# Tidying of the layer-norm helpers' signatures and of the scratch-buffer naming in the carry phase

A Trainium2 kernel in raw Bass, reviewed for correctness before it was run.

## The reference

~~~python
import numpy as np
import jax
import jax.numpy as jnp
def _softmax(x, axis=-1):
    return jax.nn.softmax(x, axis=axis)
def _gelu(x):
    return jax.nn.gelu(x, approximate=True)
def _silu(x):
    return jax.nn.silu(x)
def _sigmoid(x):
    return jax.nn.sigmoid(x)
def _layernorm(x, axis=-1, eps=1e-05):
    m = jnp.mean(x, axis=axis, keepdims=True)
    v = jnp.var(x, axis=axis, keepdims=True)
    return (x - m) / jnp.sqrt(v + eps)
def _scatter_add(tgt, idx, src, axis=0):
    return tgt.at[idx].add(src)
def _segment_sum(src, seg, n):
    return jax.ops.segment_sum(src, seg, n)
kernel_name = 'mk_gnn_preln_d4_gnn_r8_69f7ee'
def setup_inputs(seed: int=0):
    np.random.seed(seed)
    _w = jnp.asarray
    def _rec_inputs():
        import jax
        import jax.numpy as jnp
        _gk = jax.random.key(seed)
        x = -0.0006008 + 1.001 * jax.random.normal(jax.random.fold_in(_gk, 1), (12500, 64), jnp.float32)
        src = jax.random.randint(jax.random.fold_in(_gk, 2), (200000,), 0, 12500, jnp.int32)
        dst = jax.random.randint(jax.random.fold_in(_gk, 3), (200000,), 0, 12500, jnp.int32)
        _o = jnp.argsort(dst, stable=True)
        src = src[_o]
        dst = dst[_o]
        edge_attr_16 = -5.3897e-05 + 0.999841 * jax.random.normal(jax.random.fold_in(_gk, 12), (200000, 16), jnp.float32)
        edge_type_8 = jax.random.randint(jax.random.fold_in(_gk, 14), (200000,), 0, 8, jnp.int32)
        edge_weight = jax.random.uniform(jax.random.fold_in(_gk, 15), (200000,), jnp.float32, 0.0, 1)
        edge_weight1 = jax.random.uniform(jax.random.fold_in(_gk, 16), (200000, 1), jnp.float32, 0.0, 1)
        node_type_4 = jax.random.randint(jax.random.fold_in(_gk, 17), (12500,), 0, 4, jnp.int32)
        return (x, src, dst, edge_attr_16, edge_type_8, edge_weight, edge_weight1, node_type_4)
    x, src, dst, edge_attr_16, edge_type_8, edge_weight, edge_weight1, node_type_4 = _rec_inputs()
    def _L0_gnn_setup():
        import jax, jax.numpy as jnp
        import numpy as np
        N, E = (5000, 80000)
        IN, H, HS = (64, 4, 16)
        NT, ET = (4, 8)
        def typed_linear(x, W, types):
            out = jnp.zeros((x.shape[0], W.shape[-1]), x.dtype)
            for t in range(W.shape[0]):
                out = out + jnp.where((types == t)[:, None], x @ W[t], 0.0)
            return out
        def typed_head_linear(z, W, types):
            out = jnp.zeros_like(z)
            for t in range(W.shape[1]):
                out = out + jnp.where((types == t)[:, None, None], jnp.einsum('ehd,hdo->eho', z, W[:, t]), 0.0)
            return out
        key = jax.random.key(seed)
        ks = jax.random.split(key, 12)
        x = jax.random.normal(ks[0], (N, IN), jnp.float32)
        ntype = jax.random.randint(ks[1], (N,), 0, NT)
        etype = jax.random.randint(ks[2], (E,), 0, ET)
        src = jax.random.randint(ks[3], (E,), 0, N)
        dst = jax.random.randint(ks[4], (E,), 0, N)
        s_in = 1.0 / np.sqrt(IN).astype(np.float32)
        s_hs = 1.0 / np.sqrt(HS).astype(np.float32)
        s_m = 1.0 / np.sqrt(H * HS).astype(np.float32)
        Wk = jax.random.normal(ks[5], (NT, IN, H * HS), jnp.float32) * s_in
        Wq = jax.random.normal(ks[6], (NT, IN, H * HS), jnp.float32) * s_in
        Wv = jax.random.normal(ks[7], (NT, IN, H * HS), jnp.float32) * s_in
        Wa = jax.random.normal(ks[8], (NT, H * HS, H * HS), jnp.float32) * s_m
        rel_att = jax.random.normal(ks[9], (H, ET, HS, HS), jnp.float32) * s_hs
        rel_msg = jax.random.normal(ks[10], (H, ET, HS, HS), jnp.float32) * s_hs
        rel_pri = jnp.ones((H, ET), jnp.float32)
        return {'x': x, 'ntype': ntype, 'etype': etype, 'src': src, 'dst': dst, 'Wk': Wk, 'Wq': Wq, 'Wv': Wv, 'Wa': Wa, 'rel_att': rel_att, 'rel_msg': rel_msg, 'rel_pri': rel_pri}
    _L0_gnn_all = _L0_gnn_setup()
    _L0_gnn_in = {k: v for k, v in _L0_gnn_all.items() if k in ('Wk', 'Wq', 'Wv', 'Wa', 'rel_att', 'rel_msg', 'rel_pri')}
    del _L0_gnn_all
    def _L1_gnn_setup():
        import jax, jax.numpy as jnp
        import numpy as np
        N_NODES = 6250
        N_EDGES = 100000
        IN_DIM = 64
        OUT_DIM = 64
        NEG_SLOPE = 0.01
        def _forward(v, pre_w, Wa, att_w, Wg, gate_w, src, dst):
            N = v.shape[0]
            z = v @ Wa
            z_src = z[src]
            z_dst = z[dst]
            e = jnp.concatenate([pre_w * z_src, z_dst], axis=1) @ att_w
            e = jax.nn.leaky_relu(e, NEG_SLOPE)[:, 0]
            e_max = jax.ops.segment_max(e, dst, num_segments=N)
            e_max = jnp.where(jnp.isfinite(e_max), e_max, 0.0)
            ex = jnp.exp(e - e_max[dst])
            denom = jax.ops.segment_sum(ex, dst, num_segments=N)
            alpha = ex / jnp.maximum(denom[dst], 1e-30)
            h = jax.ops.segment_sum(alpha[:, None] * z_src, dst, num_segments=N)
            pw = pre_w * v[src]
            gate_proj = pw @ Wg
            deg = jax.ops.segment_sum(jnp.ones((src.shape[0],), v.dtype), dst, num_segments=N)
            max_feat = jax.ops.segment_max(gate_proj, dst, num_segments=N)
            max_feat = jnp.where(deg[:, None] > 0, max_feat, 0.0)
            mean_feat = jax.ops.segment_sum(pw, dst, num_segments=N) / jnp.maximum(deg, 1.0)[:, None]
            g_comb = jnp.concatenate([v, max_feat, mean_feat], axis=1)
            g_val = jax.nn.sigmoid(g_comb @ gate_w)
            return g_val * h
        key = jax.random.key(seed)
        ks = jax.random.split(key, 8)
        gain = np.sqrt(2.0)
        def xavier(k, shape):
            fan_in, fan_out = (shape[0], shape[1])
            std = gain * np.sqrt(2.0 / (fan_in + fan_out))
            return jax.random.normal(k, shape, dtype=jnp.float32) * std
        return {'v': jax.random.normal(ks[0], (N_NODES, IN_DIM), dtype=jnp.float32), 'pre_w': jax.random.uniform(ks[1], (N_EDGES, 1), dtype=jnp.float32), 'Wa': xavier(ks[2], (IN_DIM, OUT_DIM)), 'att_w': xavier(ks[3], (2 * OUT_DIM, 1)), 'Wg': xavier(ks[4], (IN_DIM, OUT_DIM)), 'gate_w': xavier(ks[5], (2 * IN_DIM + OUT_DIM, 1)), 'src': jax.random.randint(ks[6], (N_EDGES,), 0, N_NODES, dtype=jnp.int32), 'dst': jax.random.randint(ks[7], (N_EDGES,), 0, N_NODES, dtype=jnp.int32)}
    _L1_gnn_all = _L1_gnn_setup()
    _L1_gnn_in = {k: v for k, v in _L1_gnn_all.items() if k in ('Wa', 'att_w', 'Wg', 'gate_w')}
    del _L1_gnn_all
    def _L2_gnn_setup():
        import jax, jax.numpy as jnp
        import numpy as np
        import math
        N = 12500
        E = 800000
        F_IN = 64
        F_OUT = 64
        ORDER = 4
        key = jax.random.key(seed)
        k1, k2, k3, k4, k5 = jax.random.split(key, 5)
        x = jax.random.normal(k1, (N, F_IN), dtype=jnp.float32)
        rows = jax.random.randint(k2, (E,), 0, N)
        cols = jax.random.randint(k3, (E,), 0, N)
        vals = jax.random.uniform(k4, (E,), dtype=jnp.float32)
        coeff = jax.random.normal(k5, (F_OUT, ORDER), dtype=jnp.float32)
        return {'x': x, 'rows': rows, 'cols': cols, 'vals': vals, 'coeff': coeff, 'ind': 0}
    _L2_gnn_all = _L2_gnn_setup()
    _L2_gnn_in = {k: v for k, v in _L2_gnn_all.items() if k in ('coeff',)}
    del _L2_gnn_all
    def _L3_gnn_setup():
        import jax, jax.numpy as jnp
        import numpy as np
        N, E, D, ED, H, O = (12500, 200000, 64, 16, 64, 64)
        key = jax.random.key(seed)
        ks = jax.random.split(key, 8)
        fan_in = 2 * D + ED
        s = 1.0 / np.sqrt(fan_in)
        return {'x': jax.random.normal(ks[0], (N, D), dtype=jnp.float32), 'edge_attr': jax.random.normal(ks[1], (E, ED), dtype=jnp.float32), 'edge_index': jax.random.randint(ks[2], (2, E), 0, N, dtype=jnp.int32), 'W1': jax.random.normal(ks[3], (fan_in, H), dtype=jnp.float32) * s, 'b1': jnp.zeros((H,), dtype=jnp.float32), 'W2': jax.random.normal(ks[4], (2 * H + ED, H), dtype=jnp.float32) * s, 'b2': jnp.zeros((H,), dtype=jnp.float32), 'W3': jax.random.normal(ks[5], (2 * H + ED, O), dtype=jnp.float32) * s, 'b3': jnp.zeros((O,), dtype=jnp.float32)}
    _L3_gnn_all = _L3_gnn_setup()
    _L3_gnn_in = {k: v for k, v in _L3_gnn_all.items() if k in ('W1', 'b1', 'W2', 'b2', 'W3', 'b3')}
    del _L3_gnn_all
    return {'x': x, 'src': src, 'dst': dst, 'edge_attr_16': edge_attr_16, 'edge_type_8': edge_type_8, 'edge_weight': edge_weight, 'edge_weight1': edge_weight1, 'node_type_4': node_type_4, 'L0_gnn_Wk': _L0_gnn_in['Wk'], 'L0_gnn_Wq': _L0_gnn_in['Wq'], 'L0_gnn_Wv': _L0_gnn_in['Wv'], 'L0_gnn_Wa': _L0_gnn_in['Wa'], 'L0_gnn_rel_att': _L0_gnn_in['rel_att'], 'L0_gnn_rel_msg': _L0_gnn_in['rel_msg'], 'L0_gnn_rel_pri': _L0_gnn_in['rel_pri'], 'L1_gnn_Wa': _L1_gnn_in['Wa'], 'L1_gnn_att_w': _L1_gnn_in['att_w'], 'L1_gnn_Wg': _L1_gnn_in['Wg'], 'L1_gnn_gate_w': _L1_gnn_in['gate_w'], 'L2_gnn_coeff': _L2_gnn_in['coeff'], 'L3_gnn_W1': _L3_gnn_in['W1'], 'L3_gnn_b1': _L3_gnn_in['b1'], 'L3_gnn_W2': _L3_gnn_in['W2'], 'L3_gnn_b2': _L3_gnn_in['b2'], 'L3_gnn_W3': _L3_gnn_in['W3'], 'L3_gnn_b3': _L3_gnn_in['b3']}
def reference(x, src, dst, edge_attr_16, edge_type_8, edge_weight, edge_weight1, node_type_4, L0_gnn_Wk, L0_gnn_Wq, L0_gnn_Wv, L0_gnn_Wa, L0_gnn_rel_att, L0_gnn_rel_msg, L0_gnn_rel_pri, L1_gnn_Wa, L1_gnn_att_w, L1_gnn_Wg, L1_gnn_gate_w, L2_gnn_coeff, L3_gnn_W1, L3_gnn_b1, L3_gnn_W2, L3_gnn_b2, L3_gnn_W3, L3_gnn_b3):
    import jax
    import jax.numpy as jnp
    def _L0_gnn_ref(x, ntype, etype, src, dst, Wk, Wq, Wv, Wa, rel_att, rel_msg, rel_pri):
        import jax, jax.numpy as jnp
        import numpy as np
        N, E = (5000, 80000)
        IN, H, HS = (64, 4, 16)
        NT, ET = (4, 8)
        def typed_linear(x, W, types):
            out = jnp.zeros((x.shape[0], W.shape[-1]), x.dtype)
            for t in range(W.shape[0]):
                out = out + jnp.where((types == t)[:, None], x @ W[t], 0.0)
            return out
        def typed_head_linear(z, W, types):
            out = jnp.zeros_like(z)
            for t in range(W.shape[1]):
                out = out + jnp.where((types == t)[:, None, None], jnp.einsum('ehd,hdo->eho', z, W[:, t]), 0.0)
            return out
        n = x.shape[0]
        h_heads, hs = (rel_att.shape[0], rel_att.shape[-1])
        sqrt_d = jnp.asarray(np.sqrt(hs), x.dtype)
        k = typed_linear(x, Wk, ntype).reshape(n, h_heads, hs)
        q = typed_linear(x, Wq, ntype).reshape(n, h_heads, hs)
        v = typed_linear(x, Wv, ntype).reshape(n, h_heads, hs)
        ke, qe, ve = (k[src], q[dst], v[src])
        kw = typed_head_linear(ke, rel_att, etype)
        qw = typed_head_linear(qe, rel_att, etype)
        a = (kw * qw).sum(-1) * rel_pri[:, etype].T / sqrt_d
        m = typed_head_linear(ve, rel_msg, etype)
        amax = jax.ops.segment_max(a, dst, num_segments=n)
        ex = jnp.exp(a - amax[dst])
        denom = jax.ops.segment_sum(ex, dst, num_segments=n)
        alpha = ex / denom[dst]
        h = jax.ops.segment_sum(m * alpha[:, :, None], dst, num_segments=n)
        h = h.reshape(n, h_heads * hs)
        return typed_linear(h, Wa, ntype)
    def _L1_gnn_ref(v, pre_w, Wa, att_w, Wg, gate_w, src, dst):
        import jax, jax.numpy as jnp
        import numpy as np
        N_NODES = 6250
        N_EDGES = 100000
        IN_DIM = 64
        OUT_DIM = 64
        NEG_SLOPE = 0.01
        def _forward(v, pre_w, Wa, att_w, Wg, gate_w, src, dst):
            N = v.shape[0]
            z = v @ Wa
            z_src = z[src]
            z_dst = z[dst]
            e = jnp.concatenate([pre_w * z_src, z_dst], axis=1) @ att_w
            e = jax.nn.leaky_relu(e, NEG_SLOPE)[:, 0]
            e_max = jax.ops.segment_max(e, dst, num_segments=N)
            e_max = jnp.where(jnp.isfinite(e_max), e_max, 0.0)
            ex = jnp.exp(e - e_max[dst])
            denom = jax.ops.segment_sum(ex, dst, num_segments=N)
            alpha = ex / jnp.maximum(denom[dst], 1e-30)
            h = jax.ops.segment_sum(alpha[:, None] * z_src, dst, num_segments=N)
            pw = pre_w * v[src]
            gate_proj = pw @ Wg
            deg = jax.ops.segment_sum(jnp.ones((src.shape[0],), v.dtype), dst, num_segments=N)
            max_feat = jax.ops.segment_max(gate_proj, dst, num_segments=N)
            max_feat = jnp.where(deg[:, None] > 0, max_feat, 0.0)
            mean_feat = jax.ops.segment_sum(pw, dst, num_segments=N) / jnp.maximum(deg, 1.0)[:, None]
            g_comb = jnp.concatenate([v, max_feat, mean_feat], axis=1)
            g_val = jax.nn.sigmoid(g_comb @ gate_w)
            return g_val * h
        return _forward(v, pre_w, Wa, att_w, Wg, gate_w, src, dst)
    def _L2_gnn_ref(x, rows, cols, vals, coeff, ind):
        import jax, jax.numpy as jnp
        import numpy as np
        import math
        N = 12500
        E = 800000
        F_IN = 64
        F_OUT = 64
        ORDER = 4
        order = coeff.shape[1]
        exps = jnp.asarray([float(math.factorial(i)) for i in range(order)], dtype=x.dtype)
        xs = x.sum(axis=1)
        g = xs[cols]
        data = vals[:, None] ** exps[None, :] * g[:, None]
        U = jax.ops.segment_sum(data, rows, num_segments=x.shape[0])
        return U @ coeff.T
    def _L3_gnn_ref(x, edge_attr, edge_index, W1, b1, W2, b2, W3, b3):
        import jax, jax.numpy as jnp
        import numpy as np
        N, E, D, ED, H, O = (12500, 200000, 64, 16, 64, 64)
        src = edge_index[0]
        dst = edge_index[1]
        n_nodes = x.shape[0]
        def conv(h, W, b):
            m = jnp.concatenate([h[dst], h[src], edge_attr], axis=1) @ W + b
            return jax.ops.segment_sum(m, dst, num_segments=n_nodes)
        h = jax.nn.relu(conv(x, W1, b1))
        h = jax.nn.relu(conv(h, W2, b2))
        return conv(h, W3, b3)
    edge_index = jnp.stack([src, dst])
    h = jnp.maximum(_layernorm(x, axis=-1), 0.0)
    x = x + _L0_gnn_ref(h, node_type_4, edge_type_8, src, dst, L0_gnn_Wk, L0_gnn_Wq, L0_gnn_Wv, L0_gnn_Wa, L0_gnn_rel_att, L0_gnn_rel_msg, L0_gnn_rel_pri)
    h = jnp.maximum(_layernorm(x, axis=-1), 0.0)
    x = x + _L1_gnn_ref(h, edge_weight1, L1_gnn_Wa, L1_gnn_att_w, L1_gnn_Wg, L1_gnn_gate_w, src, dst)
    h = jnp.maximum(_layernorm(x, axis=-1), 0.0)
    x = x + _L2_gnn_ref(h, src, dst, edge_weight, L2_gnn_coeff, 0)
    h = jnp.maximum(_layernorm(x, axis=-1), 0.0)
    x = x + _L3_gnn_ref(h, edge_attr_16, edge_index, L3_gnn_W1, L3_gnn_b1, L3_gnn_W2, L3_gnn_b2, L3_gnn_W3, L3_gnn_b3)
    return x
_drawn_inputs = setup_inputs
def setup_inputs(seed=0):
    import zlib
    import numpy as np
    out = dict(_drawn_inputs(seed))
    spreads = {'L0_gnn_rel_pri': (1.0, 0.6),
     'L3_gnn_b1': (0.0, 0.1),
     'L3_gnn_b2': (0.0, 0.597),
     'L3_gnn_b3': (0.0, 2.0)}
    factors = {'x': 8.0,
     'edge_weight1': 200.0,
     'L0_gnn_Wk': 8.0,
     'L0_gnn_Wq': 8.0,
     'L0_gnn_Wv': 8.0,
     'L0_gnn_Wa': 8.0,
     'L0_gnn_rel_att': 8.0,
     'L0_gnn_rel_msg': 8.0,
     'L1_gnn_Wa': 200.0,
     'L1_gnn_att_w': 200.0,
     'L1_gnn_Wg': 64.0,
     'L1_gnn_gate_w': 41.905}
    for name, (base, spread) in spreads.items():
        noise = np.random.default_rng([zlib.crc32(name.encode()), seed]).standard_normal(out[name].shape)
        drawn = base * np.exp(spread * noise) if base else spread * noise
        out[name] = jnp.asarray(drawn.astype(out[name].dtype))
    for name, factor in factors.items():
        out[name] = (out[name] * factor).astype(out[name].dtype)
    return out
~~~

## The kernel before

This version passed the check below.

Parts that the change does not touch are left out, as marked.

~~~python
from contextlib import ExitStack
import numpy as np
import concourse.bass as bass
from concourse import mybir
ALU = mybir.AluOpType
ACT = mybir.ActivationFunctionType
AX = mybir.AxisListType.X
F32 = mybir.dt.float32
BF16 = mybir.dt.bfloat16
I32 = mybir.dt.int32
U32 = mybir.dt.uint32
P = 128
N = 12500
E = 200000
D = 64
H = 4
HS = D // H
NT = 4
ET = 8
ED = 16
T = -(-N // P)
NP = T * P
FULL = N // P
REST = N - FULL * P
C = 46
J = -(-E // (P * C)) * C
NC = J // C
EP = P * J
LAST = E - (P - 1) * J
assert NC % 2 == 0 and 0 < LAST < J and T % 2 == 0
PAIRS = NC // 2
CS = C // 2
SPAIRS = J // CS // 2
GRP = 14
assert T % GRP == 0
BIG = 1e30
EPS = 1e-5
# ... lines 38 to 41 left out
ARENA = 25600
# ... lines 43 to 48 left out
CARRIER = {}
# ... lines 50 to 60 left out
def alloc(nc, ctx):
    g = Gnn()
    def sb(name, shape, dt=F32):
        return ctx.enter_context(nc.sbuf_tensor(name, shape, dt))
    def dram(name, shape, dt=F32):
        return nc.dram_tensor(name, shape, dt, kind="Internal").ap()
# ... lines 67 to 98 left out
    def new_pool_sem(name):
        made.append(ctx.enter_context(nc.semaphore(f"pool{len(made)}_{name}")))
# ... lines 101 to 117 left out
def new_sem(nc, ctx, name):
    handle = ctx.enter_context(nc.semaphore(name))
# ... lines 120 to 130 left out
LAYER = []
# ... lines 132 to 154 left out
def load_phase(nc, ctx, g, a):
# ... lines 156 to 178 left out
    with nc.psum_tensor("ld_att", [P, ET, D], F32) as ps_att, \
            nc.psum_tensor("ld_b", [P, ET, D], F32) as ps_b, \
            nc.psum_tensor("ld_w", [P, 512], F32) as ps_w, nc.Block() as block:
# ... lines 182 to 233 left out
        def _(act):
# ... lines 235 to 239 left out
            zero(g.s_start[0:EP, :].rearrange("(p j) a -> p (j a)", p=P), zeros[:, 0:J])
            for rows, width in ((g.rows0, R0), (g.rows1, R1), (g.rows3, R3), (g.rows3b, D)):
                zero(rows[EP:EP + P, :], zeros[:, 0:width])
                zero(rows[EP + P:EP + P + 1, :], zeros[0:1, 0:width])
            act.wait_ge(s_zero, 16 * n_zero[0])
        @block.gpsimd
        def _(pool):
            pool.memset(g.ident[:, :], 0.0).then_inc(s_const, 1)
            pool.iota(iota_i, pattern=[[1, P]], base=0, channel_multiplier=0).then_inc(s_const, 1)
            pool.wait_ge(s_const, 2)
            pool.affine_select(out=g.ident[:, :], in_=g.ident[:, :], compare_op=ALU.not_equal, fill=1.0,
                               base=0, pattern=[[-1, P]], channel_multiplier=1).then_inc(s_const, 1)
        @block.vector
        def _(dve):
# ... lines 254 to 273 left out
            dve.wait_ge(s_v, 2)
            v.tensor_scalar(g.pen[:, :], g.keep[:, :], 1.0, BIG, ALU.subtract, ALU.mult)
            v.tensor_reduce(g.small[:, 0, 0:1], g.keep[:, :], AX, ALU.min).then_inc(s_v, 1)
            dve.wait_ge(s_const, 2)
# ... lines 278 to 294 left out
            dve.wait_ge(s_v, 8)
            v.tensor_scalar(g.penT[:, :], g.allT[:, :], 1.0, BIG, ALU.subtract, ALU.mult)
            for k in range(NT):
                v.tensor_scalar(g.onehot_type[:, :, k], ps_w[:, 384:384 + T], float(k), None, ALU.is_equal)
# ... lines 299 to 308 left out
        @block.tensor
        def _(pe):
            pe.wait_ge(s_const, 3)
            pe.wait_ge(s_load, 16 * nin[0])
            for t in range(ET):
                ins = nc.tensor.transpose(ps_att[0:D, t, :], att[0:D, t, :], g.ident[0:D, 0:D])
            ins.then_inc(s_pe, 1)
            pe.wait_ge(s_v, 6)
            for t in range(ET):
                ins = nc.tensor.matmul(ps_b[0:D, t, :], attT[0:D, t, :], attT[0:D, t, :], start=True, stop=True)
            ins.then_inc(s_pe, 1)
            nc.tensor.transpose(ps_w[:, 0:P], g.allT[:, :], g.ident[:, :])
            nc.tensor.transpose(ps_w[:, 384:384 + T], tyf[0:T, :], g.ident[0:T, 0:T])
            nc.tensor.transpose(ps_w[0:D, P:P + D], g.W1[0:D, 0:D], g.ident[0:D, 0:D]).then_inc(s_pe, 1)
            pe.wait_ge(s_v, 9)
            nc.tensor.matmul(ps_w[:, 260:260 + D], a2cols[0:D, :], waT[0:D, 0:D], start=True, stop=True)
            nc.tensor.matmul(ps_w[:, 256:258], waT[0:D, :], vecs[0:D, 0:2], start=True, stop=True)\
              .then_inc(s_pe, 1)
def norm_steps(nc, dve, act_done, g, sq, s_v, base, s_root):
    v = nc.vector
    mean, var, rstd = (g.small[:, k, :] for k in range(3))
    full = [P, T, D]
    v.tensor_reduce(mean, g.X[:, :, :], AX, ALU.add).then_inc(s_v, 1)
    dve.wait_ge(s_v, base + 1)
    v.tensor_scalar(mean, mean, 1.0 / D, None, ALU.mult).then_inc(s_v, 1)
    dve.wait_ge(s_v, base + 2)
    v.tensor_tensor(g.H[:, :, :], g.X[:, :, :], mean.unsqueeze(2).to_broadcast(full), ALU.subtract).then_inc(s_v, 1)
    dve.wait_ge(s_v, base + 3)
    v.tensor_tensor(sq, g.H[:, :, :], g.H[:, :, :], ALU.mult).then_inc(s_v, 1)
    dve.wait_ge(s_v, base + 4)
    v.tensor_reduce(var, sq, AX, ALU.add).then_inc(s_v, 1)
    dve.wait_ge(s_v, base + 5)
    v.tensor_scalar(var, var, 1.0 / D, EPS, ALU.mult, ALU.add).then_inc(s_v, 1)
    dve.wait_ge(s_root, 1)
    v.reciprocal(rstd, var).then_inc(s_v, 1)
    dve.wait_ge(s_v, base + 7)
    v.scalar_tensor_tensor(out=g.H[:, :, :], in0=g.H[:, :, :], scalar=0.0,
                           in1=rstd.unsqueeze(2).to_broadcast(full), op0=ALU.max, op1=ALU.mult).then_inc(s_v, 1)
    return base + 8
def root_step(nc, act, g, s_v, base, s_root):
    var = g.small[:, 1, :]
    act.wait_ge(s_v, base + 6)
    nc.scalar.activation(var, var, ACT.Sqrt).then_inc(s_root, 1)
NORM_OPS = 8
def norm_buffers(g, at):
    xs, at = view(g, at, GRP, D)
    mean, at = view(g, at, GRP)
    var, at = view(g, at, GRP)
    return (xs, mean, var), at
def norm_cols(nc, dve, g, i, bufs, s_n, s_root):
    v = nc.vector
    xs, mean, var = bufs
    cols, full = sl(i, GRP, 0, GRP), [P, GRP, D]
    done = lambda n: dve.wait_ge(s_n, i * NORM_OPS + n)
    v.tensor_scalar(xs, g.X[:, cols, :], 1.0 / D, None, ALU.mult).then_inc(s_n, 1)
    done(1)
    v.tensor_reduce(mean, xs, AX, ALU.add).then_inc(s_n, 1)
    done(2)
    v.tensor_tensor(g.H[:, cols, :], g.X[:, cols, :], mean.unsqueeze(2).to_broadcast(full), ALU.subtract)\
     .then_inc(s_n, 1)
# ... lines 369 to 373 left out
    v.tensor_scalar(var, var, 1.0 / D, EPS, ALU.mult, ALU.add).then_inc(s_n, 1)
    dve.wait_ge(s_root, i + 1)
    v.reciprocal(var, var).then_inc(s_n, 1)
    done(7)
    v.scalar_tensor_tensor(out=g.H[:, cols, :], in0=g.H[:, cols, :], scalar=0.0,
                           in1=var.unsqueeze(2).to_broadcast(full), op0=ALU.max, op1=ALU.mult).then_inc(s_n, 1)
def norm_root(nc, act, i, bufs, s_n, s_root):
    act.wait_ge(s_n, i * NORM_OPS + 6)
    nc.scalar.activation(bufs[2], bufs[2], ACT.Sqrt).then_inc(s_root, 1)
def scatter_starts(pool, g, rows, value, s_scat):
    for t in range(T):
# ... lines 385 to 398 left out
def attention_nodes_phase(nc, ctx, g):
    sem = lambda n: new_sem(nc, ctx, "an_" + n)
    s_v, s_root, s_hm, s_tr, s_ht, s_kv, s_kvc, s_q, s_tab, s_tca, s_qdone, s_zero, s_blank = map(sem, (
        "v", "root", "masked", "turned", "turned_copied", "kv", "kv_copied", "q_copied", "tab", "tab_copied",
        "q_stored", "zeroed", "blank"))
# ... lines 404 to 408 left out
    GROUP = -(-T // PAIRS)
    TAIL = T - (PAIRS - 1) * GROUP
# ... lines 411 to 419 left out
    zeros, at = view(g, at, C * D // 2)
    sq, _ = view(g, at, T, D)
    hot_lo, hot_hi = [None] * 2, [None] * 2
    for b in range(2):
# ... lines 424 to 426 left out
    at0 = at
    assert at0 <= ARENA - J
    tri, at = view(g, at, P)
    ones, at = view(g, at, P)
# ... lines 431 to 435 left out
    f, at = view(g, at, 8)
    assert at <= ARENA - J
    incl, tot, offs, start, has = (g.small[:, k, :] for k in range(3, 8))
    tab = g.tab0.rearrange("(t p e) c -> t p (e c)", p=P, e=ET)
    q_rows = g.q_start[0:EP, :].rearrange("(p c j) f -> p c (j f)", p=P, c=2 * NC)
    with ExitStack() as inner:
        bank = lambda n: inner.enter_context(nc.psum_tensor("an_" + n, [P, 512], F32))
        ps_c = bank("count")
        ps_t = bank("turn")
        ps_k = [bank(f"kv{b}") for b in range(2)]
        ps_b = [[bank(f"tab{b}{k}") for k in range(2)] for b in range(2)]
        block = inner.enter_context(nc.Block())
        def steps(eng, body):
            body(0, GROUP)
            with eng.Fori(1, PAIRS - 1) as i:
                body(i, GROUP)
            body(PAIRS - 1, TAIL)
        @block.vector
        def _(dve):
            v = nc.vector
            v.memset(zeros, 0.0).then_inc(s_blank, 1)
            norm_steps(nc, dve, None, g, sq, s_v, 0, s_root)
            dve.wait_ge(s_v, 8)
            def body(i, n):
                wait(dve, s_tr, i * GROUP)
                v.tensor_tensor(hm[:, 0:n, :].rearrange("p a (k f) -> p a k f", k=NT),
                                g.H[:, sl(i, GROUP, 0, n), :].unsqueeze(2).to_broadcast([P, n, NT, D]),
                                g.onehot_type[:, sl(i, GROUP, 0, n), :].unsqueeze(3).to_broadcast([P, n, NT, D]),
                                ALU.mult).then_inc(s_hm, 1)
                for b in range(2):
                    wait(dve, s_cnt, i * 2 + (b - 1))
                    cols = sl(i, 2 * C, b * C, C)
                    v.tensor_tensor(hot_lo[b], g.iota_b[:, :].unsqueeze(1).to_broadcast([P, C, P]),
                                    lo[:, cols].unsqueeze(2).to_broadcast([P, C, P]), ALU.is_equal)
                    v.tensor_tensor(hot_hi[b], g.iota_b[:, 0:T].unsqueeze(1).to_broadcast([P, C, T]),
                                    hi[:, cols].unsqueeze(2).to_broadcast([P, C, T]), ALU.is_equal)\
                     .then_inc(s_hot, 1)
            steps(dve, body)
            dve.wait_ge(s_cnt, NC)
            dve.wait_ge(s_const, 5)
# ... lines 476 to 484 left out
            dve.wait_ge(s_d, 2)
            v.tensor_tensor_scan(out=offs, data0=ones[:, 0:T], data1=tot, initial=0.0,
                                 op0=ALU.mult, op1=ALU.add).then_inc(s_d, 1)
            dve.wait_ge(s_d, 3)
# ... lines 489 to 500 left out
            dve.wait_ge(s_d, 9)
            v.tensor_tensor(g.start_i[:, :], start, node, ALU.add).then_inc(s_start, 1)
            v.tensor_scalar(g.end_i[:, :], incl, float(EP), None, ALU.add).then_inc(s_start, 1)
            dve.wait_ge(s_lkd, 16)
            v.tensor_copy(f[:, 0:1], look)
            v.tensor_scalar(f[:, 1:2], part, float(J), float(J), ALU.mult, ALU.add)
            v.tensor_scalar(f[:, 2:3], part, 1.0 + EP, None, ALU.add).then_inc(s_d, 1)
            dve.wait_ge(s_d, 10)
            v.tensor_tensor(f[:, 3:4], f[:, 0:1], f[:, 1:2], ALU.is_lt)
            v.tensor_tensor(f[:, 4:5], f[:, 0:1], f[:, 2:3], ALU.subtract).then_inc(s_d, 1)
            dve.wait_ge(s_d, 11)
            v.tensor_tensor(f[:, 5:6], f[:, 3:4], g.keep[:, 0:1], ALU.mult).then_inc(s_d, 1)
            dve.wait_ge(s_d, 12)
            v.tensor_tensor(f[:, 6:7], f[:, 5:6], f[:, 4:5], ALU.mult).then_inc(s_d, 1)
            dve.wait_ge(s_d, 13)
            v.tensor_tensor(g.fix[:, :], f[:, 6:7], f[:, 2:3], ALU.add)
        @block.scalar
        def _(act):
            root_step(nc, act, g, s_v, 0, s_root)
            def copy_turned(i, x):
                act.wait_ge(s_tr, i * GROUP + (x + 1))
                wait(act, s_kv, i * GROUP + (x - 1))
                nc.scalar.copy(ht[x % 2], ps_t[:, 0:2 * P]).then_inc(s_ht, 1)
            def copy_kv(i, x):
                b = x % 2
                act.wait_ge(s_kv, i * GROUP + (x + 1))
                wait(act, s_tab, i * GROUP + (x - 1))
                nc.scalar.copy(kv[b], ps_k[b][:, 0:P]).then_inc(s_kvc, 1)
                nc.scalar.copy(q[:, sl(i, GROUP, x, 1), :].rearrange("p a f -> p (a f)"), ps_k[b][:, P:P + D])\
                  .then_inc(s_q, 1)
            def copy_tab(i, x):
                b = x % 2
                act.wait_ge(s_tab, i * GROUP + (x + 1))
                wait(act, s_st[b], i * (GROUP // 2 * 16) + x // 2 * 16)
                nc.scalar.copy(tb[b][:, 0:512], ps_b[b][0][:, :])
                nc.scalar.copy(tb[b][:, 512:1024], ps_b[b][1][:, :]).then_inc(s_tca, 1)
            def body(i, n):
# ... lines 538 to 546 left out
        def _(pe):
            def turn(i, x):
# ... lines 549 to 551 left out
                for k in range(2):
                    ins = nc.tensor.transpose(ps_t[:, k * P:k * P + P], hm[:, x, 2 * k * D:2 * k * D + 2 * D],
                                              g.ident[:, :])
                ins.then_inc(s_tr, 1)
            def project(i, x):
# ... lines 557 to 617 left out
        def _(pool):
            pool.memset(tri, 1.0).then_inc(s_const, 1)
            pool.memset(ones, 1.0).then_inc(s_const, 1)
            pool.iota(node_i, pattern=[[P, T]], base=0, channel_multiplier=1).then_inc(s_const, 1)
            pool.iota(part_i, pattern=[[0, 1]], base=0, channel_multiplier=1).then_inc(s_const, 1)
            pool.wait_ge(s_const, 4)
            pool.affine_select(out=tri, in_=tri, compare_op=ALU.is_ge, fill=0.0, base=0,
# ... lines 625 to 645 left out
def load_indices(sp, i, b, table, idx, s_idx, s_gath):
    wait(sp, s_gath[b], i * (16 * C))
    sp.dma_start(idx[b], table[:, sl(i, 2 * C, b * C, C)]).then_inc(s_idx[b], 16)
def store_rows(eng, i, b, rows, width, out, s_rows, s_stored):
    wait(eng, s_rows, i * 2 + (b + 1))
    dest = rows[0:EP, :].rearrange("(p j) f -> p j f", p=P)[:, sl(i, 2 * C, b * C, C), 0:width]
    eng.dma_start(dest, out[b]).then_inc(s_stored[b], 16)
def attention_edges_phase(nc, ctx, g):
# ... lines 654 to 667 left out
    a_, at = view(g, at, C, H)
    decay, at = view(g, at, C, H)
    prob, at = view(g, at, C, H)
    q_rows = g.q_start[0:EP, :].rearrange("(p j) f -> p j f", p=P)
    with nc.Block() as block:
# ... lines 673 to 690 left out
        def _(act):
            def body(i):
                for b in range(2):
                    act.wait_ge(s_args, i * 2 + (b + 1))
                    nc.scalar.activation(decay, decay, ACT.Exp)
                    nc.scalar.activation(prob, prob, ACT.Exp).then_inc(s_exp, 1)
                    store_rows(act, i, b, g.rows0, R0, out, s_rows, s_st)
            loop(act, PAIRS, body)
        @block.vector
        def _(dve):
            v = nc.vector
            v.memset(out[1][:, C - 1, 0:D + H], 0.0)
            v.memset(out[1][:, C - 1, D + H:R0], -BIG).then_inc(s_init, 1)
            dve.wait_ge(s_init, 1)
            dve.wait_ge(s_first, 16)
            def body(i):
                for b in range(2):
# ... lines 708 to 712 left out
                    for f in range(D):
                        ins = v.tensor_tensor_scan(out=qin[b][:, :, f], data0=g.keep[:, cols], data1=qin[b][:, :, f],
                                                   initial=qin[1 - b][:, C - 1, f:f + 1], op0=ALU.mult, op1=ALU.add)
                    ins.then_inc(s_qe, 1)
# ... lines 717 to 725 left out
                    for h in range(H):
                        m = D + H + h
                        ins = v.tensor_tensor_scan(out=o[:, :, m], data0=g.pen[:, cols], data1=a_[:, :, h],
                                                   initial=before[:, C - 1, m:m + 1], op0=ALU.add, op1=ALU.max)
                    ins.then_inc(s_max, 1)
                    dve.wait_ge(s_max, c + 1)
                    v.tensor_tensor(decay, g.pen[:, cols].unsqueeze(2).to_broadcast([P, C, H]),
                                    o[:, :, D + H:R0], ALU.subtract)
                    v.tensor_tensor(prob, a_, o[:, :, D + H:R0], ALU.subtract).then_inc(s_diff, 1)
                    dve.wait_ge(s_diff, c + 1)
                    v.tensor_tensor(decay[:, 1:C, :], decay[:, 1:C, :], o[:, 0:C - 1, D + H:R0], ALU.add)
                    v.tensor_tensor(decay[:, 0, :], decay[:, 0, :], before[:, C - 1, D + H:R0], ALU.add)\
                     .then_inc(s_args, 1)
                    dve.wait_ge(s_exp, c + 1)
                    v.tensor_tensor(kvr[b][:, :, D:2 * D].rearrange("p j (h d) -> p j h d", h=H),
                                    kvr[b][:, :, D:2 * D].rearrange("p j (h d) -> p j h d", h=H),
                                    prob.unsqueeze(3).to_broadcast([P, C, H, HS]), ALU.mult).then_inc(s_wtd, 1)
                    dve.wait_ge(s_wtd, c + 1)
                    for f in range(D):
                        v.tensor_tensor_scan(out=o[:, :, f], data0=decay[:, :, f // HS], data1=kvr[b][:, :, D + f],
                                             initial=before[:, C - 1, f:f + 1], op0=ALU.mult, op1=ALU.add)
                    for h in range(H):
                        ins = v.tensor_tensor_scan(out=o[:, :, D + h], data0=decay[:, :, h], data1=prob[:, :, h],
                                                   initial=before[:, C - 1, D + h:D + h + 1],
                                                   op0=ALU.mult, op1=ALU.add)
                    ins.then_inc(s_rows, 1)
            loop(dve, PAIRS, body)
    return out[1]
def carry_phase(nc, ctx, g, tag, rows, width, last, soft=None, peak=None, plain=None):
    sem = lambda n: new_sem(nc, ctx, tag + "_" + n)
    s_v, s_pe, s_a, s_put = map(sem, ("v", "pe", "a", "put"))
    s_row = pool_sem(g, "fixed_rows")
    at = 0
    at = ARENA - 13 * (P + 2)
    bufs = []
    for _ in range(12):
        x, at = view(g, at, P + 1)
        bufs.append(x)
    rep, carry_m, carry_s, decay, own, own_s, back_m, back_s, top, x1, x2, row = bufs
    row, at = view(g, ARENA - 13 * (P + 2) - 140, width)
    row_rep = x1
    with nc.psum_tensor(tag + "_t", [P, 512], F32) as ps, nc.psum_tensor(tag + "_b", [P, 512], F32) as pb, \
            nc.Block() as block:
        first, count = (soft or peak or plain)[0:2]
        group2 = peak if soft and peak else None
        @block.gpsimd
        def _(pool):
            fix = bass.IndirectOffsetOnAxis(ap=g.fix[:, 0:1].bitcast(U32), axis=0)
            pool.indirect_dma_start(out=row, out_offset=None, in_=rows, in_offset=fix)\
                .then_inc(s_row, 16)
            pool.wait_ge(s_put, 1)
            pool.indirect_dma_start(out=rows, out_offset=fix, in_=row, in_offset=None).then_inc(s_row, 16)
            pool.wait_ge(s_row, 32)
        if plain:
            @block.tensor
            def _(pe):
                nc.tensor.transpose(ps[0:count, 0:P], last[:, first:first + count], g.ident[:, :]).then_inc(s_pe, 1)
                pe.wait_ge(s_v, 2)
                nc.tensor.transpose(pb[:, 0:count], carry_s[0:count, 0:P], g.ident[0:count, 0:count]).then_inc(s_pe, 1)
            @block.vector
            def _(dve):
                v = nc.vector
                v.memset(carry_s[:, 0:1], 0.0).then_inc(s_v, 1)
                dve.wait_ge(s_pe, 1)
                v.tensor_tensor_scan(out=carry_s[0:count, 1:P + 1], data0=g.allT[0:count, :],
                                     data1=ps[0:count, 0:P], initial=0.0, op0=ALU.mult, op1=ALU.add).then_inc(s_v, 1)
                dve.wait_ge(s_pe, 2)
                dve.wait_ge(s_row, 16)
                v.tensor_tensor(row[:, first:first + count], row[:, first:first + count], pb[:, 0:count], ALU.add)\
                 .then_inc(s_put, 1)
        else:
            maxima = soft[2]
            def spread_maxima(v, to, of):
                for m, f, k in maxima:
                    if m is None:
                        ins = v.memset(to[:, f:f + k], 0.0)
                    else:
                        ins = v.tensor_copy(to[:, f:f + k], of[:, m:m + 1].to_broadcast([P, k]))
                return ins
            @block.tensor
            def _(pe):
                nc.tensor.transpose(ps[0:count, 0:P], last[:, 0:count], g.ident[:, :])
                pe.wait_ge(s_v, 2)
                nc.tensor.transpose(ps[0:count, P:2 * P], rep[:, 0:count], g.ident[:, :])
                if group2:
                    k0, k = group2
                    nc.tensor.transpose(ps[0:k, 2 * P:3 * P], last[:, k0:k0 + k], g.ident[:, :]).then_inc(s_pe, 1)
                else:
                    nc.tensor.transpose(ps[0:count, 2 * P:3 * P], last[:, 0:count], g.ident[:, :]).then_inc(s_pe, 1)
                pe.wait_ge(s_v, 9)
                nc.tensor.transpose(pb[:, 0:count], carry_m[0:count, 0:P], g.ident[0:count, 0:count])
                ins = nc.tensor.transpose(pb[:, P:P + count], carry_s[0:count, 0:P], g.ident[0:count, 0:count])
                if group2:
                    ins = nc.tensor.transpose(pb[:, 2 * P:2 * P + k], x2[0:k, 0:P], g.ident[0:k, 0:k])
                ins.then_inc(s_pe, 1)
            @block.scalar
            def _(act):
                act.wait_ge(s_v, 6)
                nc.scalar.activation(decay[0:count, 0:P], decay[0:count, 0:P], ACT.Exp)
                nc.scalar.activation(own[0:count, 0:P], own[0:count, 0:P], ACT.Exp).then_inc(s_a, 1)
                act.wait_ge(s_v, 12)
                nc.scalar.activation(back_m[:, 0:count], back_m[:, 0:count], ACT.Exp)
                nc.scalar.activation(row_rep[:, 0:count], row_rep[:, 0:count], ACT.Exp).then_inc(s_a, 1)
            @block.vector
            def _(dve):
                v = nc.vector
                v.memset(carry_m[:, 0:1], -BIG)
                v.memset(x2[:, 0:1], -BIG)
                v.memset(carry_s[:, 0:1], 0.0).then_inc(s_v, 1)
                spread_maxima(v, rep, last).then_inc(s_v, 1)
                dve.wait_ge(s_pe, 1)
                v.tensor_tensor_scan(out=carry_m[0:count, 1:P + 1], data0=g.penT[0:count, :],
                                     data1=ps[0:count, P:2 * P], initial=-BIG, op0=ALU.add, op1=ALU.max)\
                 .then_inc(s_v, 1)
                if group2:
                    k = group2[1]
                    v.tensor_tensor_scan(out=x2[0:k, 1:P + 1], data0=g.penT[0:k, :],
                                         data1=ps[0:k, 2 * P:3 * P], initial=-BIG, op0=ALU.add, op1=ALU.max)
                dve.wait_ge(s_v, 3)
                v.tensor_tensor(decay[0:count, 0:P], g.penT[0:count, :], carry_m[0:count, 1:P + 1], ALU.subtract)\
                 .then_inc(s_v, 1)
                dve.wait_ge(s_v, 4)
                v.tensor_tensor(decay[0:count, 0:P], decay[0:count, 0:P], carry_m[0:count, 0:P], ALU.add)\
                 .then_inc(s_v, 1)
                v.tensor_tensor(own[0:count, 0:P], ps[0:count, P:2 * P], carry_m[0:count, 1:P + 1], ALU.subtract)\
                 .then_inc(s_v, 1)
                dve.wait_ge(s_a, 1)
                v.tensor_tensor(own_s[0:count, 0:P], ps[0:count, 0:P], own[0:count, 0:P], ALU.mult).then_inc(s_v, 1)
                dve.wait_ge(s_v, 7)
                v.tensor_tensor_scan(out=carry_s[0:count, 1:P + 1], data0=decay[0:count, 0:P],
                                     data1=own_s[0:count, 0:P], initial=0.0, op0=ALU.mult, op1=ALU.add)\
                 .then_inc(s_v, 1)
                dve.wait_ge(s_row, 16)
                spread_maxima(v, row_rep, row).then_inc(s_v, 1)
                dve.wait_ge(s_pe, 2)
                dve.wait_ge(s_v, 9)
                v.tensor_tensor(top[:, 0:count], row_rep[:, 0:count], pb[:, 0:count], ALU.max).then_inc(s_v, 1)
                dve.wait_ge(s_v, 10)
                v.tensor_tensor(back_m[:, 0:count], pb[:, 0:count], top[:, 0:count], ALU.subtract).then_inc(s_v, 1)
                v.tensor_tensor(row_rep[:, 0:count], row_rep[:, 0:count], top[:, 0:count], ALU.subtract)\
                 .then_inc(s_v, 1)
                dve.wait_ge(s_a, 2)
                v.tensor_tensor(row[:, 0:count], row[:, 0:count], row_rep[:, 0:count], ALU.mult)
                v.tensor_tensor(back_s[:, 0:count], pb[:, P:P + count], back_m[:, 0:count], ALU.mult).then_inc(s_v, 1)
                dve.wait_ge(s_v, 13)
                if group2:
                    k0, k = group2
                    v.tensor_tensor(row[:, k0:k0 + k], row[:, k0:k0 + k], pb[:, 2 * P:2 * P + k], ALU.max)
                v.tensor_tensor(row[:, 0:count], row[:, 0:count], back_s[:, 0:count], ALU.add).then_inc(s_put, 1)
def attention_out_phase(nc, ctx, g, agg):
    sem = lambda n: new_sem(nc, ctx, "ao_" + n)
    s_v, s_hm, s_tr, s_ht, s_mm, s_x = map(sem, ("v", "masked", "turned", "turned_copied", "multiplied", "x"))
    s_landed, s_n, s_root = sem("landed"), sem("norm"), sem("root")
    s_end = [pool_sem(g, f"ends{b}") for b in range(2)]
    at = T * R0
# ... lines 881 to 887 left out
    with ExitStack() as inner:
        ps_t = [inner.enter_context(nc.psum_tensor(f"ao_t{b}", [P, 512], F32)) for b in range(2)]
        ps_o = [inner.enter_context(nc.psum_tensor(f"ao_o{b}", [P, 512], F32)) for b in range(2)]
        block = inner.enter_context(nc.Block())
        @block.vector
        def _(dve):
# ... lines 894 to 910 left out
            def give(i):
# ... lines 912 to 915 left out
                dve.wait_ge(s_x, i * 2 + 2)
                norm_cols(nc, dve, g, i, norm, s_n, s_root)
            take_give(dve, take, give)
        @block.gpsimd
# ... lines 920 to 922 left out
        def _(act):
            def body(i):
                turn_pairs(None, act, i, None, None, lambda y: nc.scalar.copy(ht[y % 2], ps_t[y % 2][:, :]),
                           s_hm, s_tr, s_ht, s_mm)
                norm_root(nc, act, i, norm, s_n, s_root)
            loop(act, T // GRP, body)
        @block.tensor
        def _(pe):
            def turn(y):
                for k in range(4):
                    ins = nc.tensor.transpose(ps_t[y % 2][:, k * P:k * P + P],
                                              hm[:, 2 * y + k // 2, k % 2 * P:k % 2 * P + P], g.ident[:, :])
                return ins
            def body(i):
                def multiply(y):
                    for x in (2 * y, 2 * y + 1):
# ... lines 939 to 941 left out
                        for k in range(2):
                            c = 2 * (x % 2) + k
                            ins = nc.tensor.matmul(ps_o[half][:, at_:at_ + D], ht[y % 2][:, c * P:c * P + P],
                                                   g.Wout[:, k, :], start=(k == 0), stop=(k == 1))
                    return ins
                turn_pairs(pe, None, i, turn, multiply, None, s_hm, s_tr, s_ht, s_mm)
            loop(pe, T // GRP, body)
# ... lines 949 to 981 left out
def gated_nodes_phase(nc, ctx, g):
# ... lines 983 to 986 left out
    W = 132
# ... lines 988 to 996 left out
    with ExitStack() as inner:
        ps_t = [inner.enter_context(nc.psum_tensor(f"gn_t{b}", [P, 512], F32)) for b in range(2)]
        ps_o = [inner.enter_context(nc.psum_tensor(f"gn_o{b}", [P, 512], F32)) for b in range(4)]
# ... lines 1000 to 1062 left out
def gated_edges_phase(nc, ctx, g):
# ... lines 1064 to 1078 left out
    DEN, U, M, GM = D, D + 1, D + 2, D + 3
    with nc.Block() as block:
# ... lines 1081 to 1101 left out
        def _(dve):
            v = nc.vector
            v.memset(out[1][:, C - 1, 0:M], 0.0)
            v.memset(out[1][:, C - 1, M:R1], -BIG).then_inc(s_init, 1)
            dve.wait_ge(s_init, 1)
            def body(i):
# ... lines 1108 to 1152 left out
def gated_out_phase(nc, ctx, g, agg):
# ... lines 1154 to 1158 left out
    OPS = 10
# ... lines 1160 to 1213 left out
def poly_phase(nc, ctx, g, a):
# ... lines 1215 to 1236 left out
    with nc.psum_tensor("po_0", [P, 512], F32) as ps0, nc.psum_tensor("po_1", [P, 512], F32) as ps1:
# ... lines 1238 to 1341 left out
                full = [P, T, D]
                n = 0
                for k in range(1, 4):
                    wait(dve, s_w, n)
                    v.tensor_tensor(upd, U[:, k - 1, :].unsqueeze(2).to_broadcast(full),
                                    g.coeff[:, :, k].unsqueeze(1).to_broadcast(full), ALU.mult).then_inc(s_w, 1)
                    n += 1
                    dve.wait_ge(s_w, n)
                    v.tensor_tensor(g.X[:, :, :], g.X[:, :, :], upd, ALU.add).then_inc(s_w, 1)
                    n += 1
def conv_nodes_phase(nc, ctx, g, k):
    sem = lambda n: new_sem(nc, ctx, f"cn{k}_" + n)
    s_v, s_root, s_tab = map(sem, ("v", "root", "tab"))
    sq, _ = view(g, 0, T, D)
    with nc.Block() as block:
        if k == 0:
            @block.vector
            def _(dve):
                norm_steps(nc, dve, None, g, sq, s_v, 0, s_root)
            @block.scalar
            def _(act):
                root_step(nc, act, g, s_v, 0, s_root)
        @block.sync
        def _(sp):
            if k == 0:
                wait(sp, s_v, 8)
            sp.dma_start(g.tab3.rearrange("(t p) f -> p t f", p=P), g.H[:, :, :]).then_inc(s_tab, 16)
            wait(sp, s_tab, 16)
def conv_edges_phase(nc, ctx, g, a, k):
    sem = lambda n: new_sem(nc, ctx, f"ce{k}_" + n)
    s_go, s_init, s_rows, s_pad = map(sem, ("go", "init", "rows", "pad"))
    s_idx, s_st, s_ea = ([sem(n + str(b)) for b in range(2)] for n in ("idx", "stored", "attrs"))
    s_gath = [pool_sem(g, f"gathered{b}") for b in range(2)]
    width = R3 if k == 0 else D
    at = 0
    rin, out, idx, ea = ([None] * 2 for _ in range(4))
    for b in range(2):
        rin[b], at = view(g, at, C, D)
        out[b], at = view(g, at, C, width)
        idx[b], at = view(g, at, C, dt=I32)
        ea[b], at = view(g, at, C, ED)
    EC, EJ = LAST // C, LAST % C
    flat = a["edge_attr_16"]
    with nc.Block() as block:
# ... lines 1386 to 1389 left out
        def _(sp):
# ... lines 1391 to 1398 left out
            def body_of(last):
                def body(i):
                    for b in range(2):
                        load_indices(sp, i, b, g.src_rows, idx, s_idx, s_gath)
                        if k == 0:
                            load_attrs(i, b)
                            last_attrs(i, b, last(i, b))
                return body
            wait(sp, s_init, 1)
            if k == 0:
# ... lines 1409 to 1418 left out
        def _(act):
            def body(i):
                for b in range(2):
                    store_rows(act, i, b, g.rows3 if k == 0 else g.rows3b, width, out, s_rows, s_st)
            loop(act, PAIRS, body)
        @block.vector
        def _(dve):
# ... lines 1426 to 1430 left out
            def body(i, attrs=2):
                for b in range(2):
# ... lines 1433 to 1436 left out
                    if k == 0:
# ... lines 1438 to 1442 left out
                        for f in range(ED):
                            v.tensor_tensor_scan(out=out[b][:, :, D + f], data0=g.keep[:, cols], data1=ea[b][:, :, f],
                                                 initial=out[1 - b][:, C - 1, D + f:D + f + 1],
                                                 op0=ALU.mult, op1=ALU.add)
                    for f in range(D):
                        ins = v.tensor_tensor_scan(out=out[b][:, :, f], data0=g.keep[:, cols], data1=rin[b][:, :, f],
                                                   initial=out[1 - b][:, C - 1, f:f + 1],
                                                   op0=ALU.mult, op1=ALU.add)
# ... lines 1451 to 1456 left out
            else:
                loop(dve, PAIRS, body)
    return out[1]
def conv_out_phase(nc, ctx, g, cat, k, width):
    sem = lambda n: new_sem(nc, ctx, f"co{k}_" + n)
# ... lines 1462 to 1464 left out
    HALF = GRP // 2
    at = T * (D + width)
    rows, at = view(g, at, GRP, P)
    edge, at = view(g, at, GRP, ED + 1)
# ... lines 1469 to 1472 left out
    with ExitStack() as inner:
        bank = lambda n: inner.enter_context(nc.psum_tensor(f"co{k}_{n}", [P, 512], F32))
# ... lines 1475 to 1542 left out
def graph_layers(nc, a, out):
    with ExitStack() as whole:
        g = alloc(nc, whole)
        CARRIER["sync"] = nc.sync
        CARRIER["passed"] = whole.enter_context(nc.semaphore("sync_passed"))
# ... lines 1548 to 1582 left out
        store_phase(nc, whole, g, out)
def keep_last(nc, g, last, width):
    to, _ = view(g, ARENA - 13 * (P + 2) - 140 - 140, width)
    with nc.Block() as block:
# ... lines 1587 to 1590 left out
_INS = ['x', 'src', 'dst', 'edge_attr_16', 'edge_type_8', 'edge_weight', 'edge_weight1', 'node_type_4',
# ... lines 1592 to 1594 left out
def kernel(**inputs):
# ... lines 1596 to 1601 left out
    for name in _INS:
        x = _np.ascontiguousarray(inputs[name])
        arrays[f"in_{name}_dram"] = x
        aps[name] = nc.dram_tensor(f"in_{name}_dram", x.shape, _mybir.dt.from_np(x.dtype), kind="ExternalInput").ap()
    out = nc.dram_tensor("out_0_dram", (N, D), _mybir.dt.float32, kind="ExternalOutput").ap()
# ... lines 1607 to 1610 left out
~~~

## The change

The norm helpers `norm_steps` and `root_step` lose parameters that every caller passed as constants (`act_done` as None, `base` as 0), and `norm_steps` loses a return value that its callers ignore. In `carry_phase` the scratch views get names that say what they hold: `row_rep` for the replicated row maxima and `peak_carry` for the running maximum of the second group. The twelfth view, which was rebound at once to a separate place, is no longer made. The emitted instructions, addresses and semaphore counts are meant to stay as they were.

~~~diff
--- before.py
+++ after.py
@@ -323,32 +323,31 @@
             pe.wait_ge(s_v, 9)
             nc.tensor.matmul(ps_w[:, 260:260 + D], a2cols[0:D, :], waT[0:D, 0:D], start=True, stop=True)
             nc.tensor.matmul(ps_w[:, 256:258], waT[0:D, :], vecs[0:D, 0:2], start=True, stop=True)\
               .then_inc(s_pe, 1)
-def norm_steps(nc, dve, act_done, g, sq, s_v, base, s_root):
+def norm_steps(nc, dve, g, sq, s_v, s_root):
     v = nc.vector
     mean, var, rstd = (g.small[:, k, :] for k in range(3))
     full = [P, T, D]
     v.tensor_reduce(mean, g.X[:, :, :], AX, ALU.add).then_inc(s_v, 1)
-    dve.wait_ge(s_v, base + 1)
+    dve.wait_ge(s_v, 1)
     v.tensor_scalar(mean, mean, 1.0 / D, None, ALU.mult).then_inc(s_v, 1)
-    dve.wait_ge(s_v, base + 2)
+    dve.wait_ge(s_v, 2)
     v.tensor_tensor(g.H[:, :, :], g.X[:, :, :], mean.unsqueeze(2).to_broadcast(full), ALU.subtract).then_inc(s_v, 1)
-    dve.wait_ge(s_v, base + 3)
+    dve.wait_ge(s_v, 3)
     v.tensor_tensor(sq, g.H[:, :, :], g.H[:, :, :], ALU.mult).then_inc(s_v, 1)
-    dve.wait_ge(s_v, base + 4)
+    dve.wait_ge(s_v, 4)
     v.tensor_reduce(var, sq, AX, ALU.add).then_inc(s_v, 1)
-    dve.wait_ge(s_v, base + 5)
+    dve.wait_ge(s_v, 5)
     v.tensor_scalar(var, var, 1.0 / D, EPS, ALU.mult, ALU.add).then_inc(s_v, 1)
     dve.wait_ge(s_root, 1)
     v.reciprocal(rstd, var).then_inc(s_v, 1)
-    dve.wait_ge(s_v, base + 7)
+    dve.wait_ge(s_v, 7)
     v.scalar_tensor_tensor(out=g.H[:, :, :], in0=g.H[:, :, :], scalar=0.0,
                            in1=rstd.unsqueeze(2).to_broadcast(full), op0=ALU.max, op1=ALU.mult).then_inc(s_v, 1)
-    return base + 8
-def root_step(nc, act, g, s_v, base, s_root):
+def root_step(nc, act, g, s_v, s_root):
     var = g.small[:, 1, :]
-    act.wait_ge(s_v, base + 6)
+    act.wait_ge(s_v, 6)
     nc.scalar.activation(var, var, ACT.Sqrt).then_inc(s_root, 1)
 NORM_OPS = 8
 def norm_buffers(g, at):
     xs, at = view(g, at, GRP, D)
@@ -453,9 +452,9 @@
         @block.vector
         def _(dve):
             v = nc.vector
             v.memset(zeros, 0.0).then_inc(s_blank, 1)
-            norm_steps(nc, dve, None, g, sq, s_v, 0, s_root)
+            norm_steps(nc, dve, g, sq, s_v, s_root)
             dve.wait_ge(s_v, 8)
             def body(i, n):
                 wait(dve, s_tr, i * GROUP)
                 v.tensor_tensor(hm[:, 0:n, :].rearrange("p a (k f) -> p a k f", k=NT),
@@ -515,9 +514,9 @@
             dve.wait_ge(s_d, 13)
             v.tensor_tensor(g.fix[:, :], f[:, 6:7], f[:, 2:3], ALU.add)
         @block.scalar
         def _(act):
-            root_step(nc, act, g, s_v, 0, s_root)
+            root_step(nc, act, g, s_v, s_root)
             def copy_turned(i, x):
                 act.wait_ge(s_tr, i * GROUP + (x + 1))
                 wait(act, s_kv, i * GROUP + (x - 1))
                 nc.scalar.copy(ht[x % 2], ps_t[:, 0:2 * P]).then_inc(s_ht, 1)
@@ -754,17 +753,15 @@
 def carry_phase(nc, ctx, g, tag, rows, width, last, soft=None, peak=None, plain=None):
     sem = lambda n: new_sem(nc, ctx, tag + "_" + n)
     s_v, s_pe, s_a, s_put = map(sem, ("v", "pe", "a", "put"))
     s_row = pool_sem(g, "fixed_rows")
-    at = 0
     at = ARENA - 13 * (P + 2)
     bufs = []
-    for _ in range(12):
+    for _ in range(11):
         x, at = view(g, at, P + 1)
         bufs.append(x)
-    rep, carry_m, carry_s, decay, own, own_s, back_m, back_s, top, x1, x2, row = bufs
-    row, at = view(g, ARENA - 13 * (P + 2) - 140, width)
-    row_rep = x1
+    rep, carry_m, carry_s, decay, own, own_s, back_m, back_s, top, row_rep, peak_carry = bufs
+    row, _ = view(g, ARENA - 13 * (P + 2) - 140, width)
     with nc.psum_tensor(tag + "_t", [P, 512], F32) as ps, nc.psum_tensor(tag + "_b", [P, 512], F32) as pb, \
             nc.Block() as block:
         first, count = (soft or peak or plain)[0:2]
         group2 = peak if soft and peak else None
@@ -815,9 +812,9 @@
                 pe.wait_ge(s_v, 9)
                 nc.tensor.transpose(pb[:, 0:count], carry_m[0:count, 0:P], g.ident[0:count, 0:count])
                 ins = nc.tensor.transpose(pb[:, P:P + count], carry_s[0:count, 0:P], g.ident[0:count, 0:count])
                 if group2:
-                    ins = nc.tensor.transpose(pb[:, 2 * P:2 * P + k], x2[0:k, 0:P], g.ident[0:k, 0:k])
+                    ins = nc.tensor.transpose(pb[:, 2 * P:2 * P + k], peak_carry[0:k, 0:P], g.ident[0:k, 0:k])
                 ins.then_inc(s_pe, 1)
             @block.scalar
             def _(act):
                 act.wait_ge(s_v, 6)
@@ -829,18 +826,18 @@
             @block.vector
             def _(dve):
                 v = nc.vector
                 v.memset(carry_m[:, 0:1], -BIG)
-                v.memset(x2[:, 0:1], -BIG)
+                v.memset(peak_carry[:, 0:1], -BIG)
                 v.memset(carry_s[:, 0:1], 0.0).then_inc(s_v, 1)
                 spread_maxima(v, rep, last).then_inc(s_v, 1)
                 dve.wait_ge(s_pe, 1)
                 v.tensor_tensor_scan(out=carry_m[0:count, 1:P + 1], data0=g.penT[0:count, :],
                                      data1=ps[0:count, P:2 * P], initial=-BIG, op0=ALU.add, op1=ALU.max)\
                  .then_inc(s_v, 1)
                 if group2:
                     k = group2[1]
-                    v.tensor_tensor_scan(out=x2[0:k, 1:P + 1], data0=g.penT[0:k, :],
+                    v.tensor_tensor_scan(out=peak_carry[0:k, 1:P + 1], data0=g.penT[0:k, :],
                                          data1=ps[0:k, 2 * P:3 * P], initial=-BIG, op0=ALU.add, op1=ALU.max)
                 dve.wait_ge(s_v, 3)
                 v.tensor_tensor(decay[0:count, 0:P], g.penT[0:count, :], carry_m[0:count, 1:P + 1], ALU.subtract)\
                  .then_inc(s_v, 1)
@@ -1356,12 +1353,12 @@
     with nc.Block() as block:
         if k == 0:
             @block.vector
             def _(dve):
-                norm_steps(nc, dve, None, g, sq, s_v, 0, s_root)
+                norm_steps(nc, dve, g, sq, s_v, s_root)
             @block.scalar
             def _(act):
-                root_step(nc, act, g, s_v, 0, s_root)
+                root_step(nc, act, g, s_v, s_root)
         @block.sync
         def _(sp):
             if k == 0:
                 wait(sp, s_v, 8)
~~~

## The check

The check is the build for the chip, then a run in the instruction-level simulator with its race detector on. The run must end, and the outputs must be finite and agree with the reference within bounds. The ways it can end:

A. it passes
B. a data race: two accesses to the same memory (SBUF, PSUM or DRAM) that nothing orders, a PSUM bank conflict among them
C. a semaphore race: a wait that different increments can meet, or an increment or clear that is not ordered with a wait and can change what the wait sees
D. deadlock or hang: instructions wait on each other for ever, whether the build finds the cycle, the simulator stops, or the run times out
E. NaN or inf turns up in an output or on the way
F. wrong values: finite, but they differ from the reference by more than the check allows
G. a read of memory that was never written or still holds another tile's data, or an access out of bounds
H. the build refuses the kernel: no space, an operand or instruction that the hardware rules do not allow, or a check of the builder such as low-precision accumulation
I. the chip stops the program with an error

## The review, before the run

The riskiest part is the Python signature change, because an unconverted caller would stop the build. Callers of `norm_steps` in view are `attention_nodes_phase` and `conv_nodes_phase` with `k == 0`. Both now pass `(nc, dve, g, sq, s_v, s_root)`, matching the definition in order. Both `root_step` calls pass `(nc, act, g, s_v, s_root)`. The removed return value was used at neither site.

Some regions are not printed, including parts of the gated and polynomial phases. The structure suggests no whole-array norm there. `attention_out_phase` already writes normalised columns through `norm_cols`, so the gated layer starts from a ready `g.H`. A whole-array norm is needed at the start and after `poly_phase` updates all of `g.X`, and those are the two visible sites. A hidden old-style call is the least closed suspicion.

**Norm semaphores.** With base 0 the old waits were 1, 2, 3, 4, 5 and 7 on VectorE and 6 on ScalarE; the new literals are the same.
- The increments in order are mean 1, scaled mean 2, subtract 3, square 4, reduce 5, variance 6, reciprocal 7 and final product 8.
- ScalarE waits for 6 before the in-place `ACT.Sqrt`. VectorE waits for `s_root` at 1 before `v.reciprocal(rstd, var)`.
- Consumers still wait for 8: `dve.wait_ge(s_v, 8)` in the attention phase and `wait(sp, s_v, 8)` before the table store.
- Each phase makes its own `s_v`, as before, and neither helper runs inside a loop.

**Carry buffers.** The tuple has eleven names: rep, carry_m, carry_s, decay, own, own_s, back_m, back_s, top, row_rep, peak_carry. The loop now makes eleven views, so unpacking succeeds.
- `row_rep` is tenth, where `x1` was, and `peak_carry` is eleventh, where `x2` was. Every address stays put.
- The dropped view was last, so removing it moves nothing.
- The base is 25600 - 13·130 = 23910. Eleven views of 129 words end at 25329, inside the arena.
- `row` still starts at 23770 and has 140 words before the scratch. The attention width is `D + 2H` = 72, and the gated width, with columns from `GM = D + 3`, appears to be 131. Both fit.
- `at` is not read after `row` is made, so `row, _ =` is harmless, and the deleted `at = 0` was overwritten by the next line.

**Remaining references.** `carry_phase` is printed in full. `x2` had three uses besides the tuple: the memset of column 0, the scan into columns 1 to P, and the transpose into `pb[:, 2 * P:2 * P + k]`. All three are renamed. `x1` appeared only in the removed alias. ScalarE's `Exp` and VectorE's arithmetic use `row_rep`, which still exists in the enclosing scope. No inner function assigns either name, so there is no unbound local.

**Carry ordering.** In the soft path `s_v` counts: the initial memsets 1, rep 2, carry_m 3, decay 4 and 5, own 6, own_s 7, carry_s 8, row_rep 9, top 10, back_m 11, row difference 12, back_s 13. TensorE waits for 2 and 9; ScalarE waits for 6 and 12. The `peak_carry` scan still has no increment of its own and is issued before the instruction that makes `s_v` 4, so TensorE's wait for 9 covers it exactly as before. VectorE reads `pb` after `s_pe` reaches 2.

**Uninitialised reads.** Column 0 of `peak_carry` is memset to `-BIG`, and columns 1 to P-1 come from the scan for the first `k` partitions. The transpose reads exactly `[0:k, 0:P]`. The plain path uses `carry_s` and `row` only.

**PSUM, DMA and numerics.** No bank, accumulate flag, indirect offset, dtype or constant changes. The `fix` gather and scatter keep their order through `s_put` and `s_row`.

With the instruction stream and addresses unchanged, the result of the earlier passing version should carry over. The least trusted place is an unseen caller of the norm helpers.

A 96%, B 0.5%, C 0.5%, D 0.5%, E 0.2%, F 0.6%, G 0.5%, H 1.1%, I 0.1%.

Forecast: A.

## The result

The version passed the check.

## Why

The pass fits a change that leaves the emitted instructions, their addresses and their semaphore values as they were in the version that had already passed.

**Norm helpers.** Every printed old caller passed `base` as 0, so `base + 6` becomes `act.wait_ge(s_v, 6)` and the VectorE waits become 1, 2, 3, 4, 5 and 7. The sixth increment comes from `v.tensor_scalar(var, var, 1.0 / D, EPS, ALU.mult, ALU.add)`. ScalarE therefore takes its square root in place only after the variance is complete, and VectorE waits for `s_root` before `v.reciprocal(rstd, var)`.

A literal of 5 in `root_step` would have released ScalarE while VectorE might still be writing `var` in place, with nothing ordering the two. The consumers still wait for 8, the count made by the final product. The return value that was removed is used by no printed caller.

**Callers.** The new definitions take six and five positional arguments. All four printed calls, two to each helper, supply them in the new order. An old-style call left behind would have raised a Python argument error during the build. The pass therefore also rules out such a call in the omitted lines, as far as the build reaches them.

**Scratch views.** The tuple has eleven names and the loop is `for _ in range(11)`. Leaving 12 there would have stopped the build at the unpacking. The dropped view was the last one, and its name was rebound at once by the next line, so no earlier view moves. `row_rep` stands tenth, in the place of `x1`, and `peak_carry` eleventh, in the place of `x2`. `row` takes its start from its own expression, `ARENA - 13 * (P + 2) - 140`, and `at` is not read after it.

**Keeping `row_rep` and `peak_carry` apart.** This separation matters. In the soft path, `spread_maxima(v, row_rep, row).then_inc(s_v, 1)` makes `s_v` 9. TensorE does `pe.wait_ge(s_v, 9)` and only afterwards, where `group2` is set, transposes `peak_carry[0:k, 0:P]`.

Had the cleanup given both names one view, the spread would have overwritten the leading `count` columns of the second group's running maxima before every such transpose. Every wait would still have been met, so the likely outcome is wrong values and not a race or a hang. As written they are separate 129-word requests. All three uses of `x2` (memset, scan and transpose) were renamed together.

**The scan without its own increment.** The `peak_carry` scan signals nothing itself. It is issued ahead of the subtraction that makes `s_v` 4, on the same VectorE queue, and TensorE waits for 9. The change does not touch this order.

**What stays open.** The body of `view` and all but the first two lines of `new_sem` are among the omitted lines, so that skipping one `view` call has no side effect is inferred from its use and from the pass. No instruction listings of the two versions are shown, so their identity is read from the source. No variant with a slip was run; the failures described above are not run.

## On a chip

No chip run of either version is shown; since the code suggests the same instruction stream, whatever was open for the earlier version stays open, no more and no less. One such matter is the square root in `root_step`: the Trainium skill's page "ScalarE: Activation LUTs" gives it a loose generation budget and advises checking its error empirically, and a simulator pass does not measure the silicon's table.

## The review in hindsight

The forecast was right. The step that decided it was comparing positions instead of names: eleven names against eleven views, with `row_rep` tenth where `x1` was and `peak_carry` eleventh where `x2` was, so that "Every address stays put." Matching each new wait literal with `base` at 0, and recounting `s_v` up to 13 in the soft path, closed the semaphore side.

It named an unseen caller of the norm helpers as the least trusted place, said that an unconverted caller would stop the build, and gave build refusal the largest of its failure chances, 1.1%. That was a fair place for the remaining doubt, since omitted lines could not be checked, and the pass has now closed it for the code that the build executes.

One point was left brief. It said TensorE's wait for 9 covers the `peak_carry` scan without saying that this rests on VectorE finishing its queue in order. The conclusion stands, and the change does not alter that order. No flaw affected the result.

## What to carry to other kernels

In a cleanup that renames or drops scratch views carved in sequence, match names to views by position and check that only the last view disappears, because dropping an earlier one moves the views carved after it in that sequence. When a parameter that was always a constant is removed, substitute it in every wait, recount the increments, and confirm that every caller follows the new order. When an alias is replaced by a direct name, check that two buffers alive at the same time still have separate storage.
